# A change to a kernel

A Trainium2 kernel in raw Bass. Each change is traced through the code before it is run; then its result is given, and at the end why.

## The inputs

From the reference program:

~~~python
kernel_name = 'mk_macaron_d2_jaxref_r8_0b451f'
~~~

The reference program's inputs, by name, type and shape:

~~~text
L0_attn_x: float32 [4, 1024, 128]
L0_attn_w_qkv: float32 [384, 128]
L0_attn_b_qkv: float32 [384]
L0_attn_w_proj: float32 [128, 128]
L0_attn_b_proj: float32 [128]
L0_ffn_router_w: float32 [8, 128]
L0_ffn_w_gate: float32 [8, 256, 128]
L0_ffn_w_up: float32 [8, 256, 128]
L0_ffn_w_down: float32 [8, 128, 256]
L1_attn_Wq: float32 [16, 128, 8]
L1_attn_Wk: float32 [16, 128, 8]
L1_attn_Wv: float32 [16, 128, 8]
L1_attn_gn_weight: float32 [128]
L1_attn_gn_bias: float32 [128]
L1_attn_Wout: float32 [128, 128]
L1_ffn_w_gate: float32 [352, 128]
L1_ffn_w_up: float32 [352, 128]
L1_ffn_w_down: float32 [128, 352]
~~~

## The kernel

This version passes the check below. Parts that the changes do not touch are left out, as marked.

~~~python
import concourse.bass as bass
from concourse import mybir
from contextlib import ExitStack
F32 = mybir.dt.float32
F32R = mybir.dt.float32r
BF16 = mybir.dt.bfloat16
I32 = mybir.dt.int32
ALU = mybir.AluOpType
ACT = mybir.ActivationFunctionType
AX = mybir.AxisListType
P = 128
BATCH, SEQ, C = 4, 1024, 128
TOKENS = BATCH * SEQ
TILES = TOKENS // P
GT = 4
GROUPS = TILES // GT
GW = GT * P
# ... lines 18 to 23 left out
HEADS, HD = 16, 8
BT = SEQ // P
ATT_SCALE = HD ** -0.5
PARTS = 3
PAIRS = PARTS * PARTS * HD
JH = 4
HG = HEADS // JH
AG = BATCH * HG
SLOTS = 3
INNER, FB = 352, 16
NB_C, NB_I = C // FB, INNER // FB
# ... lines 35 to 39 left out
    def turn(self, base):
        self.base, self.k = base, 0
# ... lines 42 to 45 left out
def stage_sems(ctx, nc, name, sems):
    return {s: ctx.enter_context(nc.semaphore(f"{name}_{s}")) for s in sems.split()}
def macaron(nc, a, out, upto):
    ctx = ExitStack()
    with ctx:
        def sb(name, shape, dt=F32):
            return ctx.enter_context(nc.sbuf_tensor(name, shape, dt))
        x = sb("x", [P, TILES, C])
# ... lines 54 to 61 left out
        xn = sb("xn", [P, 2, GW])
        PS = ctx.enter_context(nc.psum_tensor("PS", [P, 8 * BANK], F32))
# ... lines 64 to 69 left out
        wd = sb("wd", [P, EXPERTS * FCH, C])
        wr = sb("wr", [P, EXPERTS])
        rank = sb("rank", [P, TILES, EXPERTS])
        xT_hi = sb("xT_hi", [P, 2 * GW], F32R)
        xT_lo = sb("xT_lo", [P, 2 * GW], F32R)
        plane = sb("plane", [P, TOKENS])
        xT, V = plane, plane[:, :].rearrange("p (t c) -> p t c", c=C)
# ... lines 77 to 83 left out
        xTf = shared[:, 3072:4096].rearrange("p (n w) -> p n w", n=2)
        parts = shared[:, 0:3072].bitcast(BF16).rearrange("p (u i k w) -> p u i k w", u=2, i=PARTS, k=2)
        O = shared[:, :].rearrange("p (t g c) -> p t g c", t=TILES, g=HG)
        probs = sb("probs", [P, 2, JH, GW])
        wg_raw, wu_raw = (probs[:, k, :, :].rearrange("p j w -> p (j w)") for k in range(2))
        qkf = probs[:, 0, :, :].rearrange("p (u k) w -> p u k w", u=2)
        rest = probs[:, 1, :, :].rearrange("p (u k) w -> p u k w", u=2)
        oT = probs[:, 0, 0:2, :]
        wqkv = sb("wqkv", [P, 3 * C])
        wproj = sb("wproj", [P, C])
        b_qk = sb("b_qk", [P, 2])
        b_v = sb("b_v", [P, C])
        b_proj = sb("b_proj", [P, C])
        ident_b = sb("ident_b", [P, P], BF16)
        qk = sb("qk", [P, SLOTS, 2, JH, SEQ], BF16)
        Vg = sb("Vg", [P, BT, JH, 32])
        OTs = sb("OTs", [P, SEQ])
        neg = sb("neg", [P, JH * BT])
        neg_r = sb("neg_r", [P, 2, JH * BT])
        neg_p = sb("neg_p", [P, PARTS, JH * BT], BF16)
        negT = sb("negT", [PARTS * JH * BT, P], BF16)
        rec = sb("rec", [P, BT, JH])
        space = qk[:, :, :, :, :].rearrange("p s k j w -> p (s k j w)").bitcast(F32)
        taken = [0]
        def carve(n):
            taken[0] += n
            assert taken[0] <= SLOTS * 2 * JH * SEQ // 2
            return space[:, taken[0] - n:taken[0]]
        wguT = sb("wguT", [P, 2 * INNER])
        wdT = sb("wdT", [P, len(CHUNKS), C])
        HW = GT * INNER
        fxn, xq, xqT, tcode, tstep = (carve(GW) for _ in range(5))
        hraw, ft1, ft2, hq = (carve(HW) for _ in range(4))
        hcode, hstep = ft1, ft2
        hqT = carve(len(CHUNKS) * GW).rearrange("p (c w) -> p c w", c=len(CHUNKS))
        tmax, tscale = carve(GT * NB_C), carve(GT * NB_C)
        amax, fscale = carve(GT * NB_I), carve(GT * NB_I)
        assert GT * NB_I >= GU_TILES * NB_C
        fsg = shared[:, 0:3 * INNER].rearrange("p (u w) -> p u w", u=3)
        wgu_raw, wgu_q = hraw[:, 0:GU_TILES * P], hq[:, 0:GU_TILES * P]
        wdn_raw, wdn_q = hqT[:, 0, :][:, 0:INNER], hqT[:, 1, :][:, 0:INNER]
        taken[0] = 0
        rxn, rxT, qd, kd = (carve(2 * P).rearrange("p (u w) -> p u w", u=2) for _ in range(4))
        pj = carve(8 * P).rearrange("p (u w) -> p u w", u=2)
        kT, vs = pj[:, :, P:2 * P], pj[:, :, 3 * P:4 * P]
        qm, vm = (carve(2 * JH * P).rearrange("p (u j w) -> p u j w", u=2, j=JH) for _ in range(2))
        rtmp, state = carve(P), carve(P)
        ro, cn = carve(2 * SEQ), carve(SEQ)
        rst = carve(12).rearrange("p (a k) -> p a k", k=3)
        moments, gm, gvar, grstd = carve(2), carve(4), carve(1), carve(1)
        pd = shared[:, 0:HG * JH * P].rearrange("p (g j l) -> p g j l", g=HG, j=JH)
        kconst = probs[:, :, :, :].rearrange("p a j w -> p (a j w)")
        at = [0]
        def const(n):
            at[0] += n
            return kconst[:, at[0] - n:at[0]]
        k_decay, k_row, k_col = const(HEADS * P), const(JH), const(JH * C).rearrange("p (j c) -> p j c", j=JH)
        k_qd, k_kd, k_blk, k_avg, k_g128 = const(P), const(C), const(C), const(C), const(1)
        wret = sb("wret", [P, 3 * C])
        wout = sb("wout", [P, C])
        gn = sb("gn", [P, 2])
        ld = stage_sems(ctx, nc, "ld", "fp4 ret wret x_first x_half x_rest w wd small ident half att ones ident_b whi wlo stored")
        ln = stage_sems(ctx, nc, "ln", "stats link rstd")
        moe = {n: stage_sems(ctx, nc, f"moe{n}", "xn xT_ps xTf xT hi lo logit_ps logits shifted exped gu silu0 silu h y x_acc")
               for n in (0, 2)}
        att = stage_sems(ctx, nc, "att", "xn xT_ps xTf qk_ps qkf_half qkv qkf rest1 part2 parts V to_dram loaded filled read neg_step "
                    "neg_p neg_rows scoredT exped pad Vg pv evac rec on oT_ps oT proj biased added")
        fw = stage_sems(ctx, nc, "fw", "zero q t_ps t")
        ffn = stage_sems(ctx, nc, "ffn", "link t_inv t_over t_exp t_step t_code xq xT_ps xT gu silu0 silu h "
                    "h_inv h_over h_exp h_step h_code hq hT_ps hT y added")
# ... lines 154 to 160 stand in the diff
            if not isinstance(value, int) or value > 0:
                eng.wait_ge(sem, value)
        def more(g, ahead=1):
            return not isinstance(g, int) or g + ahead < GROUPS
        def later(g, first):
            return not isinstance(g, int) or g >= first
        def rolled(eng, turn):
            turn(0, 0)
            turn(1, 1)
            with eng.Fori(2, GROUPS - 3, 2) as g0:
                turn(g0, 0)
                turn(g0 + 1, 1)
            turn(GROUPS - 2, 0)
            turn(GROUPS - 1, 1)
        def ln_stats(dve, g):
            for j in range(GT):
                last = dve.bn_stats(stats[:, g * GT + j, :], x[:, g * GT + j, :])
            last.then_inc(ln["stats"], 1)
        LN_LINKS = 6
        def ln_finish(pool, n, g):
            link = Chain(pool, ln["link"])
            link.turn((n * GROUPS + g) * LN_LINKS)
            st = stats[:, bass.ds(g * GT, GT), :]
            tt = pool.tensor_tensor
            pool.wait_ge(ln["stats"], n * GROUPS + g + 1)
            tt(ln_a[:, :], st[:, :, 1], st[:, :, 4], ALU.add)
            tt(ln_b[:, :], st[:, :, 1], st[:, :, 4], ALU.subtract)
            link(tt(ln_c[:, :], st[:, :, 2], st[:, :, 5], ALU.add))
            tt(mean[:, bass.ds(g * GT, GT)], ln_a[:, :], ln_half[:, :], ALU.mult)
# ... lines 190 to 194 left out
            last = tt(rstd[:, bass.ds(g * GT, GT)], ln_c[:, :], neg_half[:, 0:GT], ALU.pow)
            last.then_inc(ln["rstd"], 1)
            pool.wait_ge(ln["rstd"], n * GROUPS + g + 1)
        def normalise(dve, dst, n, g, done):
            t = g * GT
            dve.wait_ge(ln["rstd"], n * GROUPS + g + 1)
            for j in range(GT):
                last = dve.tensor_scalar(dst[:, j * P:(j + 1) * P], x[:, t + j, :], mean[:, bass.ds(t + j, 1)],
                                         rstd[:, bass.ds(t + j, 1)], ALU.subtract, ALU.mult)
            last.then_inc(done, 1)
        def moe_pe(pe, n):
            s = moe[n]
            def transposes(g, u):
                pe.wait_ge(s["xn"], g + 1)
                wait(pe, s["xT"], g - 1)
                for j in range(GT):
                    last = pe.transpose(bank(6 + u)[:, j * P:(j + 1) * P], xn[:, u, j * P:(j + 1) * P], ident[:, :])
                last.then_inc(s["xT_ps"], 1)
            def logits(g, u):
                if more(g):
                    transposes(g + 1, 1 - u)
                pe.wait_ge(s["xTf"], g + 1)
                wait(pe, s["logits"], g - 1)
                for j in range(GT):
                    last = pe.matmul(bank(4 + u)[:, j * EXPERTS:(j + 1) * EXPERTS], xTf[:, u, j * P:(j + 1) * P],
# ... lines 220 to 222 left out
            rolled(pe, logits)
            def gate_up(g, e, ready):
                for f in range(FCH):
                    w = slice((e * FCH + f) * P, (e * FCH + f + 1) * P)
                    if ready is not None:
                        pe.wait_ge(s["h"], ready + f)
                    for lhs_hi, lhs_lo, b in ((wg_hi, wg_lo, f), (wu_hi, wu_lo, 2 + f)):
                        hi, lo = (t[:, bass.ds(g % 2 * GW, GW)] for t in (xT_hi, xT_lo))
# ... lines 231 to 244 left out
            def group(g, last_group):
# ... lines 246 to 258 left out
            group(0, False)
            with pe.Fori(1, GROUPS - 1) as g:
                group(g, False)
            group(GROUPS - 1, True)
        def moe_act(act, n):
            s = moe[n]
            def copy(g, u):
                act.wait_ge(s["xT_ps"], g + 1)
                wait(act, s["logit_ps"], g - 1)
                act.activation(xTf[:, u, :], bank(6 + u), ACT.Copy).then_inc(s["xTf"], 1)
                act.activation(xT[:, bass.ds(g * GW, GW)], bank(6 + u), ACT.Copy).then_inc(s["xT"], 1)
            rolled(act, copy)
            if n == 0:
                act.wait_ge(ld["w"], 32)
                act.activation(wg_hi[:, :], wg_raw, ACT.Copy).then_inc(ld["whi"], 1)
                act.activation(wu_hi[:, :], wu_raw, ACT.Copy).then_inc(ld["whi"], 1)
# ... lines 275 to 277 left out
            def high(g):
                act.wait_ge(s["xT"], g + 1)
                act.activation(xT_hi[:, bass.ds(g % 2 * GW, GW)], xT[:, bass.ds(g * GW, GW)], ACT.Copy).then_inc(s["hi"], 1)
            def group(g, last_group):
# ... lines 282 to 292 left out
            group(0, False)
            with act.Fori(1, GROUPS - 1) as g:
                group(g, False)
            group(GROUPS - 1, True)
        def moe_pool(pool, n):
            s = moe[n]
            if n == 0:
                with pool.Fori(0, GROUPS) as g:
# ... lines 301 to 304 left out
            def low(g):
                pool.wait_ge(s["hi"], g + 1)
                pool.tensor_tensor(xT_lo[:, bass.ds(g % 2 * GW, GW)], xT[:, bass.ds(g * GW, GW)],
                                   xT_hi[:, bass.ds(g % 2 * GW, GW)].bitcast(F32), ALU.subtract).then_inc(s["lo"], 1)
            low(0)
            low(1)
            if n == 0:
                pool.wait_ge(s["lo"], 2)
                pool.memset(qk[64:P, :, :, :, :].rearrange("p s k j w -> p (s k j w)").bitcast(I32), 0x3F803F80).then_inc(ld["ones"], 1)
                pool.wait_ge(ld["ones"], 1)
            with pool.Fori(2, GROUPS) as g:
# ... lines 316 to 319 left out
        def route(dve, chain, s):
            def b(v):
                return v[:, :].unsqueeze(2).to_broadcast([P, TILES, EXPERTS])
            S, G, T0, T1, T2, T3 = scores, gates, rt[0], rt[1], rt[2], rt[3]
            m, mult, top = rv[0], rv[1], rv[2]
            src = S
            for k in range(2):
                tt = lambda o, i0, i1, op: chain(dve.tensor_tensor(o, i0, i1, op))
                chain(dve.tensor_reduce(m[:, :], src[:, :, :], AX.X, ALU.max))
# ... lines 329 to 332 left out
                dve.tensor_tensor(T0[:, :, :], src[:, :, :], b(m), ALU.subtract).then_inc(s["shifted"], 1)
# ... lines 334 to 337 left out
                tt(T2[:, :, :], src[:, :, :], b(m), ALU.is_equal)
# ... lines 339 to 341 left out
                if k == 0:
# ... lines 343 to 346 left out
                    src = T1
# ... lines 348 to 351 left out
        def moe_dve(dve, chain, n, beside=iter(())):
            s = moe[n]
            def tokens(g, u):
                wait(dve, s["xT_ps"], g - 1)
                normalise(dve, xn[:, u, :], n, g, s["xn"])
            def logits(g, u):
# ... lines 358 to 360 left out
                dve.tensor_copy(scores[:, bass.ds(g * GT, GT), :],
# ... lines 362 to 365 left out
            rolled(dve, logits)
# ... lines 367 to 373 left out
            def add(g, e):
# ... lines 375 to 382 left out
                if e == 0 and later(g, 1):
                    ln_stats(dve, g - 1)
            def group(g, last_group):
                for e in range(EXPERTS):
# ... lines 387 to 391 left out
                    if isinstance(g, int):
# ... lines 393 to 395 left out
            group(0, False)
            with dve.Fori(1, GROUPS - 1) as g:
                group(g, False)
            group(GROUPS - 1, True)
# ... lines 400 to 402 left out
        NS = JH * BT
# ... lines 404 to 411 left out
        PLACE = {use: place for place, use in enumerate(USES)}
        PER_TURN = len(USES)
        assert PER_TURN % 2 == 0
        def use_number(i, use):
            at = PLACE[use]
            if isinstance(i, int) and i < 2:
                missing = i + (1 if at > PLACE["OT"] else 0)
            else:
                missing = 2
            if isinstance(i, int) and i == AG - 1 and use == "negT":
                missing += 2 * (NEG_STEP - (STEPS - LEAD))
            if isinstance(i, int) and i >= AG:
                return LEAD_TILES + PER_TURN * AG - 2 - LEAD_TILES + (i - AG)
            return LEAD_TILES + PER_TURN * i + at - missing
        def use_bank(i, use):
            even = use_number(i if isinstance(i, int) else 2, use) % 2 == 0
            return 0 if even else 2
        def att_prep_pe(pe):
            s = att
            def transposes(g, u):
                pe.wait_ge(s["xn"], g + 1)
                wait(pe, s["xTf"], g - 1)
                for j in range(GT):
                    last = pe.transpose(bank(6 + u)[:, j * P:(j + 1) * P], xn[:, u, j * P:(j + 1) * P], ident[:, :])
                last.then_inc(s["xT_ps"], 1)
            def project(g, u):
                if more(g):
                    transposes(g + 1, 1 - u)
                pe.wait_ge(s["xTf"], g + 1)
                wait(pe, s["qkf"], g - 1)
                wait(pe, s["V"], g - 1)
                for k in range(2):
                    pe.matmul(bank(2 * k + u), wqkv[:, k * C:(k + 1) * C], xTf[:, u, :], start=True, stop=True
                              ).then_inc(s["qk_ps"], 1)
                for j in range(GT):
                    last = pe.matmul(bank(4 + u)[:, j * P:(j + 1) * P], xTf[:, u, j * P:(j + 1) * P],
                                     wqkv[:, 2 * C:3 * C], start=True, stop=True)
                last.then_inc(s["qkv"], 1)
            transposes(0, 0)
            rolled(pe, project)
        def att_prep_act(act):
            s = att
            def copy(g, u):
                act.wait_ge(s["xT_ps"], g + 1)
                wait(act, s["qkv"], g - 1)
                act.activation(xTf[:, u, :], bank(6 + u), ACT.Copy).then_inc(s["xTf"], 1)
            def second(g, u):
                act.wait_ge(s["rest1"], g + 1)
                act.activation(parts[:, u, 1, :, :], rest[:, u, :, :], ACT.Copy).then_inc(s["part2"], 1)
            def turn(g, u):
                if more(g):
                    copy(g + 1, 1 - u)
                wait(act, s["parts"], g - 1)
# ... lines 465 to 475 stand in the diff
        def att_prep_pool(pool):
            s = att
            def turn(g, u):
                pool.wait_ge(s["qkf"], g + 1)
                wait(pool, s["parts"], g - 1)
                pool.tensor_tensor(rest[:, u, :, :], qkf[:, u, :, :], parts[:, u, 0, :, :],
                                   ALU.subtract).then_inc(s["rest1"], 1)
            rolled(pool, turn)
        def att_prep_dve(dve):
            s = att
            def tokens(g, u):
                wait(dve, s["xT_ps"], g - 1)
                normalise(dve, xn[:, u, :], 1, g, s["xn"])
            def third(g, u):
                dve.wait_ge(s["part2"], g + 1)
                dve.tensor_tensor(parts[:, u, 2, :, :], rest[:, u, :, :], parts[:, u, 1, :, :],
                                  ALU.subtract).then_inc(s["parts"], 1)
            def turn(g, u):
                if more(g, 2):
                    tokens(g + 2, u)
                if later(g, 1):
                    third(g - 1, 1 - u)
                dve.wait_ge(s["qkv"], g + 1)
                dve.tensor_tensor(V[:, bass.ds(g * GT, GT), :], bank(4 + u).rearrange("p (t c) -> p t c", c=C),
                                  b_v[:, :].unsqueeze(1).to_broadcast([P, GT, C]), ALU.add).then_inc(s["V"], 1)
            tokens(0, 0)
            tokens(1, 1)
            rolled(dve, turn)
# ... lines 504 to 528 stand in the diff
            def turn(i, more):
                sp.wait_ge(s["loaded"], LOADS * (i + 1))
                if more:
                    wait(sp, s["exped"], 64 * (i - 1))
                    att_load(sp, i + 1)
                sp.wait_ge(s["read"], use_number(i, "negT") + 1)
                for part in range(PARTS):
                    row = PAIRS + part
                    sp.dma_start(qk[row:row + 1, bass.ds(i % SLOTS, 1), 0, :, :].rearrange("r o j (t w) -> r (o j t) w", w=P),
                                 negT[part * NS:(part + 1) * NS, :]).then_inc(s["neg_rows"], 16)
            turn(0, True)
            turn(1, True)
            with sp.Fori(2, AG - 1) as i:
                turn(i, True)
            turn(AG - 1, False)
        def att_pe(pe):
            s = att
            pe.wait_ge(s["V"], GROUPS)
            def score(number, b, group, m):
                j, t, slot = m // BT, m % BT, group % SLOTS
                wait(pe, s["read"], number - 1)
                q = qk[0:PAIRS, bass.ds(slot, 1), 0, j, t * P:(t + 1) * P].rearrange("r o w -> r (o w)")
                for half in range(2):
                    k = qk[0:PAIRS, bass.ds(slot, 1), 1, j, half * GW:(half + 1) * GW].rearrange("r o w -> r (o w)")
                    last = pe.matmul(bank(b + half), q, k, start=True, stop=True)
                last.then_inc(s["filled"], 1)
            def scoreT(r, n, j):
                kt, half, slot = n // 2, n % 2, r % SLOTS
                wait(pe, s["exped"], 64 * r + 4 * n + j - 1)
                k = qk[0:PAIRS + PARTS, bass.ds(slot, 1), 1, j, kt * P:(kt + 1) * P].rearrange("r o w -> r (o w)")
                q = qk[0:PAIRS + PARTS, bass.ds(slot, 1), 0, j, half * GW:(half + 1) * GW].rearrange("r o w -> r (o w)")
                pe.matmul(bank(4 + j % 2), k, q, start=True, stop=True).then_inc(s["scoredT"], 1)
            def values(r, n):
# ... lines 562 to 567 left out
                for j in range(JH):
# ... lines 569 to 571 left out
            def turn(i, first, second, third):
                def tile(m):
                    if m < NS:
                        score(use_number(i, m), use_bank(i, m), i, m)
                    elif not isinstance(i, int) or i + 1 < AG:
                        if m == NS:
                            pe.wait_ge(s["loaded"], LOADS * (i + 2))
                        score(use_number(i, m), use_bank(i, m), i + 1, m - NS)
                for n in range(STEPS):
                    m = LEAD_TILES + 2 * n
                    if second and n == 0:
                        pe.wait_ge(s["neg_rows"], 48 * i)
                    if second:
                        scoreT(i - 1, n, 0)
                        scoreT(i - 1, n, 1)
                    if first and n == NEG_STEP:
                        b = use_bank(i, "negT")
                        pe.wait_ge(s["neg_p"], i + 1)
                        pe.wait_ge(s["read"], use_number(i, "negT") - 1)
                        pe.transpose(bank(b)[0:PARTS * NS, 0:P // 2].bitcast(BF16),
                                     neg_p[:, :, :].rearrange("p i n -> p (i n)"), ident_b[:, :]).then_inc(s["filled"], 1)
                    if first:
                        tile(m)
                    if second:
                        scoreT(i - 1, n, 2)
                    if first:
                        tile(m + 1)
                    if second:
                        scoreT(i - 1, n, 3)
                    if second and n > 0:
                        values(i - 1, n - 1)
                    if third and n == 0:
                        values(i - 2, STEPS - 1)
                    if third and n == OUT_STEP:
                        b = use_bank(i, "OT")
                        pe.wait_ge(s["evac"], 2 * (i - 1))
                        pe.wait_ge(s["read"], use_number(i, "OT") - 1)
                        for t in range(BT):
                            last = pe.transpose(bank(b, 2)[:, t * P:(t + 1) * P], OTs[:, t * P:(t + 1) * P], ident[:, :])
                        last.then_inc(s["filled"], 1)
            pe.wait_ge(s["loaded"], LOADS)
# ... lines 613 to 616 left out
            with pe.Fori(2, AG - 1) as i:
# ... lines 618 to 621 left out
        def att_act(act):
            s = att
# ... lines 624 to 630 left out
            def evacuate(i, half):
                act.wait_ge(s["pv"], STEPS * (i - 2) + STEPS - 1 + half)
                if half == 0:
                    act.wait_ge(s["filled"], use_number(i - 1, "OT") + 1)
                act.activation(OTs[:, half * GW:(half + 1) * GW], bank(6 + half), ACT.Copy).then_inc(s["evac"], 1)
            def turn(i, second, third):
                for n in range(STEPS):
                    if second:
                        exps(i - 1, n, (0, 1))
                    if third and n < 2:
                        evacuate(i, n)
                    if second:
                        exps(i - 1, n, (2, 3))
            turn(1, True, False)
            with act.Fori(2, AG + 1) as i:
                turn(i, True, True)
            turn(AG + 1, False, True)
        def att_dve(dve, chain):
            s = att
            def maximum(number, b, m):
                dve.wait_ge(s["filled"], number + 1)
                dve.tensor_reduce(neg[:, m:m + 1], bank(b, 2), AX.X, ALU.max, negate=True).then_inc(s["read"], 1)
            def output(i, turn):
                dve.wait_ge(s["filled"], use_number(turn, "OT") + 1)
                ot = bank(use_bank(turn, "OT"), 2).rearrange("p (t j c) -> p t j c", j=JH, c=32)
                dve.reciprocal(rec[:, :, :], ot[:, :, :, HD]).then_inc(s["rec"], 1)
                dve.wait_ge(s["rec"], i + 1)
                o = O[:, bass.ds(i // HG * BT, BT), bass.ds(i % HG, 1), :].rearrange("p t o (j d) -> p t (o j) d", d=HD)
                dve.tensor_tensor(o, ot[:, :, :, 0:HD], rec[:, :, :].unsqueeze(3).to_broadcast([P, BT, JH, HD]),
                                  ALU.mult).then_inc(s["read"], 1)
            def split_max(i):
                dve.wait_ge(s["read"], use_number(i, NS - 1) + 1)
# ... lines 663 to 665 left out
                for k, step in enumerate(steps):
                    step().then_inc(s["neg_step"], 1)
                    dve.wait_ge(s["neg_step"], 3 * i + k + 1)
                dve.tensor_tensor(neg_p[:, 2, :], neg_r[:, 0, :], neg_p[:, 1, :], ALU.subtract).then_inc(s["neg_p"], 1)
            def rows(i):
                dve.wait_ge(s["filled"], use_number(i, "negT") + 1)
                wait(dve, s["neg_rows"], 48 * i)
                dve.tensor_copy(negT[:, :], bank(use_bank(i, "negT"))[0:PARTS * NS, 0:P // 2].bitcast(BF16)
                                ).then_inc(s["read"], 1)
            def turn(i, first, third):
                for use in USES:
                    if use == "OT":
                        if third:
                            output(i - 2, i)
                    elif use == "negT":
                        if first:
                            rows(i)
                    elif first and (use < NS or not isinstance(i, int) or i + 1 < AG):
                        maximum(use_number(i, use), use_bank(i, use), use % NS)
                        if use == NS - 1:
                            split_max(i)
# ... lines 687 to 690 left out
            with dve.Fori(2, AG - 1) as i:
# ... lines 692 to 694 left out
            dve.wait_ge(s["read"], use_number(AG, "OT") + 1)
            turn(AG + 1, False, True)
        def att_pool(pool):
            s = att
            pool.memset(Vg[:, :, :, HD:2 * HD], 1.0).then_inc(s["pad"], 1)
            pool.memset(Vg[:, :, :, 2 * HD:32], 0.0).then_inc(s["pad"], 1)
            pool.wait_ge(s["pad"], 2)
            pool.wait_ge(s["V"], GROUPS)
            def fill(r):
                wait(pool, s["pv"], STEPS * r)
                src = V[:, bass.ds(r // HG * BT, BT), bass.ds(r % HG * JH * HD, JH * HD)]
                pool.tensor_copy(Vg[:, :, :, 0:HD], src.rearrange("p t (j d) -> p t j d", d=HD)).then_inc(s["Vg"], 1)
            fill(0)
            with pool.Fori(1, AG) as r:
                fill(r)
        def att_proj_pool(pool):
            with pool.Fori(0, GROUPS) as g:
                ln_finish(pool, 2, g)
        def att_proj_pe(pe):
            s = att
            def transposes(g, u):
                pe.wait_ge(s["on"], g + 1)
                wait(pe, s["oT"], g - 1)
                for j in range(GT):
                    last = pe.transpose(bank(6 + u)[:, j * P:(j + 1) * P], xn[:, u, j * P:(j + 1) * P], ident[:, :])
# ... lines 720 to 730 left out
            rolled(pe, project)
        def att_proj_act(act):
            s = att
            def outputs(g, u):
                act.activation(xn[:, u, :], shared[:, bass.ds(g * GW, GW)], ACT.Copy).then_inc(s["on"], 1)
            def turn(g, u):
                act.wait_ge(s["oT_ps"], g + 1)
                wait(act, s["proj"], g - 1)
                act.activation(oT[:, u, :], bank(6 + u), ACT.Copy).then_inc(s["oT"], 1)
                if more(g, 2):
                    outputs(g + 2, u)
            act.wait_ge(s["read"], use_number(AG + 1, "OT") + 1)
            outputs(0, 0)
            outputs(1, 1)
            rolled(act, turn)
        def att_proj_dve(dve):
            s = att
            biased = probs[:, 1, 0, :]
            def turn(g, u):
                dve.wait_ge(s["proj"], g + 1)
                wait(dve, s["added"], g)
                dve.tensor_tensor(biased.rearrange("p (t c) -> p t c", c=C), bank(4 + u).rearrange("p (t c) -> p t c", c=C),
                                  b_proj[:, :].unsqueeze(1).to_broadcast([P, GT, C]), ALU.add).then_inc(s["biased"], 1)
                if later(g, 1):
                    ln_stats(dve, g - 1)
                dve.wait_ge(s["biased"], g + 1)
                xs = x[:, bass.ds(g * GT, GT), :].rearrange("p t c -> p (t c)")
                dve.tensor_tensor(xs, biased, xs, ALU.add).then_inc(s["added"], 1)
# ... lines 759 to 763 left out
        def fp4(dve, chain, dst, src, amax, scale, t1, t2, nb, last_mul, prescale=1.0):
# ... lines 765 to 833 left out
        def q_over_scale(pool, q, r):
            pool.wait_ge(q["inv"], r + 1)
            pool.tensor_tensor(q_blocks(q["t_code"]), q_blocks(q["src"]), q_wide(q, q["amax"]), ALU.mult).then_inc(q["over"], 1)
# ... lines 837 to 888 left out
            def turn(g):
                link.turn(T_LINKS + (c0 + g) * (T_LINKS + H_LINKS) - (1 if later(g, 1) else 0))
                if more(g):
                    tokens(g + 1)
                if later(g, 1):
                    q_exponent(dve, uq, c0 + g - 1)
                hidden(g, (0, 1))
                if later(g, 1):
                    q_push(dve, link, uq, c0 + g - 1)
                    q_pull(dve, uq)
                if more(g):
                    q_exponent(dve, tq, c0 + g + 1)
                hidden(g, (2, 3))
                if more(g):
                    q_push(dve, link, tq, c0 + g + 1)
                    q_pull(dve, tq)
                if later(g, 2):
                    add(g - 2)
                if n == 3 and later(g, 3):
                    ln_stats(dve, g - 3)
                dve.wait_ge(s["h"], (c0 + g + 1) * GT)
                q_measure(dve, link, uq, c0 + g)
# ... lines 911 to 925 left out
        def ffn_pool(pool, n):
# ... lines 927 to 929 left out
            def turn(g):
                if more(g):
                    q_over_scale(pool, tq, c0 + g + 1)
                if later(g, 1):
                    wait(pool, s["hT_ps"], 3 * (c0 + g - 1))
                    q_times_scale(pool, uq, c0 + g - 1)
                if more(g):
                    pool.wait_ge(s["xT_ps"], c0 + g + 1)
                    q_times_scale(pool, tq, c0 + g + 1)
                q_over_scale(pool, uq, c0 + g)
                if n == 3 and later(g, 3):
                    ln_finish(pool, 4, g - 3)
# ... lines 942 to 949 left out
        def ffn_act(act, n):
# ... lines 951 to 953 left out
            def hiddenT(r, c):
# ... lines 955 to 957 left out
                act.activation(hqT[0:w, c, :], bank(6 + c // 2)[0:w, :], ACT.Copy).then_inc(s["hT"], 1)
            def tokensT(g):
                act.wait_ge(s["xT_ps"], c0 + g + 1)
                wait(act, s["gu"], (c0 + g) * GT)
                act.activation(xqT, bank(7), ACT.Copy).then_inc(s["xT"], 1)
# ... lines 963 to 967 left out
            def turn(g):
                silu(g, (0, 1))
                if later(g, 1):
                    q_rounding_step(act, uq, c0 + g - 1)
                silu(g, (2, 3))
                if more(g):
                    q_rounding_step(act, tq, c0 + g + 1)
                if later(g, 1):
                    hiddenT(g - 1, 0)
                if more(g):
                    tokensT(g + 1)
                if later(g, 1):
                    hiddenT(g - 1, 1)
                    hiddenT(g - 1, 2)
# ... lines 982 to 989 left out
        def ffn_pe(pe, n):
            s = ffn
            c0 = done_groups(n)
            def tokens(g):
# ... lines 994 to 998 left out
                last.then_inc(s["xT_ps"], 1)
# ... lines 1000 to 1026 left out
            def turn(g):
                for j in range(GT - 1):
                    gate_up(g, j)
                if later(g, 2):
                    down(g - 2)
                gate_up(g, GT - 1)
                if later(g, 1):
                    hiddenT(g - 1, 0, more(g))
                if more(g):
                    tokens(g + 1)
                if later(g, 1):
                    hiddenT(g - 1, 1, more(g))
                    hiddenT(g - 1, 2, more(g))
# ... lines 1040 to 1045 left out
        Y_CHUNKS = range(3, 7)
# ... lines 1047 to 1057 left out
        def ret_pe(pe):
            s = ret
            def transposeT(k, u):
                pe.wait_ge(s["xn"], k + 1)
                wait(pe, s["pj"], k - 1)
                pe.transpose(bank(4 + u)[:, 0:P], rxn[:, u, :], ident[:, :]).then_inc(s["xT_ps"], 1)
            def project(k, u):
# ... lines 1065 to 1068 left out
                pe.matmul(o[:, 2 * P:4 * P], rxT[:, u, :], wret[:, C:3 * C], start=True, stop=True).then_inc(s["proj"], 1)
# ... lines 1070 to 1072 left out
            def batch(b, beside, final):
                for c in range(BT):
# ... lines 1075 to 1079 left out
                    for g in range(HG):
                        wait(pe, s["decayed"], HG * k + g - 3)
# ... lines 1082 to 1090 left out
                    for j in range(JH):
                        for g in range(HG):
                            if j == 0:
                                pe.wait_ge(s["decayed"], HG * k + g + 1)
# ... lines 1095 to 1112 left out
            pe.wait_ge(s["state"], BATCH * STATES)
            average(BATCH - 1).then_inc(s["averaged"], 1)
            pe.wait_ge(s["cn"], BATCH)
# ... lines 1116 to 1121 left out
        def ret_act(act):
            s = ret
            def chunk_in(k, u):
                act.wait_ge(s["xT_ps"], k + 1)
                act.activation(rxT[:, u, :], bank(4 + u)[:, 0:P], ACT.Copy).then_inc(s["xT"], 1)
                act.wait_ge(s["proj"], k + 1)
                act.activation(pj[:, u, :], bank(4 + u), ACT.Copy).then_inc(s["pj"], 1)
            def batch(b, beside, final):
                for c in range(BT):
# ... lines 1131 to 1134 left out
                    act.activation(ro[:, bass.ds(outputs_of(b) + c * P, P)], bank(6)[:, 0:P], ACT.Copy).then_inc(s["o"], 1)
# ... lines 1136 to 1157 left out
        def ret_dve(dve, chain):
            s = ret
            own = Chain(dve, s["step"])
            def norm(k, u):
                wait(dve, s["xT_ps"], k - 1)
                dve.tensor_scalar(rxn[:, u, :], x[:, k, :], mean[:, bass.ds(k, 1)], rstd[:, bass.ds(k, 1)],
                                  ALU.subtract, ALU.mult).then_inc(s["xn"], 1)
            def masks(k, u):
                dve.wait_ge(s["pj"], k + 1)
                o = pj[:, u, :]
                wait(dve, s["scoreT"], HG * (k - 1))
# ... lines 1169 to 1173 left out
            def group_moments(b):
                dve.wait_ge(s["o"], (b + 1) * BT)
                dve.wait_ge(s["o_ps"], (b + 1) * BT)
                for half in range(2):
                    last = dve.bn_stats(rst[:, 2 * half:2 * half + 2, :].rearrange("p a k -> p (a k)"),
                                        ro[:, bass.ds(outputs_of(b) + half * GW, GW)])
# ... lines 1180 to 1182 left out
                own(dve.scalar_tensor_tensor(gm[:, :], gm[:, :], SEQ / 4.0, rst[:, :, 2], ALU.mult, ALU.add))
                dve.tensor_reduce(moments[:, 1:2], gm[:, :], AX.X, ALU.add).then_inc(s["moments"], 1)
            def group_variance(b):
                dve.tensor_scalar(gm[:, 0:1], bank(7)[:, 3 * P:3 * P + 1], 0.25, None, ALU.mult)
                own(dve.tensor_scalar(gm[:, 1:2], bank(7)[:, 3 * P + 1:3 * P + 2], 1.0 / SEQ, None, ALU.mult))
# ... lines 1188 to 1190 left out
            def group_affine(b):
# ... lines 1192 to 1195 left out
                dve.tensor_scalar(cn[:, :], ro[:, bass.ds(outputs_of(b), SEQ)], gm[:, 2:3], gm[:, 3:4],
                                  ALU.mult, ALU.add).then_inc(s["cn"], 1)
            def batch(b, beside, final):
                own.turn(b * STATE_LINKS + ((b - 1) * NORM_LINKS if beside else 0))
                for c in range(BT):
# ... lines 1201 to 1206 left out
                    for g in range(HG):
                        dve.wait_ge(s["scoreT"], HG * k + g + 1)
                        dve.tensor_tensor(pd[:, g, :, :].rearrange("p j l -> p (j l)"), bank(g), k_decay[:, g * GW:(g + 1) * GW],
# ... lines 1210 to 1225 left out
                    if beside and c in Y_CHUNKS:
                        at = c - Y_CHUNKS[0]
                        if at == 2:
                            dve.wait_ge(s["added"], len(Y_CHUNKS) * (b - 1) + at)
                        xs = x[:, bass.ds((b - 1) * BT + 2 * at, 2), :].rearrange("p t c -> p (t c)")
                        dve.tensor_tensor(xs, bank(7)[:, P:3 * P], xs, ALU.add).then_inc(s["added"], 1)
                        if at == 2:
# ... lines 1233 to 1244 left out
            b = BATCH - 1
# ... lines 1246 to 1249 left out
            for half in range(2):
                dve.wait_ge(s["y"], half + 1)
                xs = x[:, bass.ds(b * BT + half * GT, GT), :].rearrange("p t c -> p (t c)")
# ... lines 1253 to 1257 left out
        def _(sp):
# ... lines 1259 to 1266 left out
            sp.dma_start(wqkv[:, :], a["w_qkv"]).then_inc(ld["att"], 16)
            sp.dma_start(wproj[:, :], a["w_proj"]).then_inc(ld["att"], 16)
            sp.dma_start(b_qk[:, :], a["b_qk"]).then_inc(ld["att"], 16)
            sp.dma_start(b_v[:, :], a["b_v"]).then_inc(ld["att"], 16)
            sp.dma_start(b_proj[:, :], a["b_proj"]).then_inc(ld["att"], 16)
            done = (moe[0]["x_acc"], E_LAST + 1)
            if upto >= 2:
                att_prep_sp(sp)
                att_sp(sp)
                done = (att["added"], GROUPS)
            if upto >= 3:
                done = (moe[2]["x_acc"], E_LAST + 1)
            if upto >= 4:
                sp.wait_ge(att["added"], GROUPS)
                sp.wait_ge(fw["zero"], 1)
                full = (GU_TILES - 1) * P
                sp.dma_start(wgu_raw[:, 0:full].rearrange("p (t c) -> p t c", c=C),
                             a["w_gu"][0:full, :].rearrange("(t p) c -> p t c", p=P)).then_inc(ld["fp4"], 16)
                sp.dma_start(wgu_raw[0:2 * INNER - full, full:full + C], a["w_gu"][full:2 * INNER, :]).then_inc(ld["fp4"], 16)
                sp.dma_start(wdn_raw, a["w_dn"]).then_inc(ld["fp4"], 16)
                done = (ffn["added"], GROUPS)
            if upto >= 5:
                sp.dma_start(kconst[:, 0:at[0]], a["ret_const"]).then_inc(ld["ret"], 16)
# ... lines 1290 to 1299 left out
        def _(pool):
            pool.memset(neg_half[:, :], -0.5).then_inc(ld["half"], 1)
            pool.memset(neg_magic[:, :], -MAGIC).then_inc(ld["half"], 1)
            for tile, value in ((ln_half, 0.5), (ln_perc, 1.0 / C), (ln_eps, LN_EPS)):
# ... lines 1304 to 1323 left out
        def _(act):
            moe_act(act, 0)
            if upto >= 2:
                act.wait_ge(ld["att"], 80)
# ... lines 1328 to 1339 left out
        def _(dve):
# ... lines 1341 to 1343 left out
            for name, first, last in (("x_half", 1, GROUPS // 2), ("x_rest", GROUPS // 2, GROUPS)):
                dve.wait_ge(ld[name], 16)
                with dve.Fori(first, last) as g:
# ... lines 1347 to 1368 left out
        def _(pe):
            pe.wait_ge(ld["ident"], 16)
            pe.wait_ge(ld["small"], 32)
            moe_pe(pe, 0)
            if upto >= 2:
                pe.wait_ge(ld["att"], 80)
                pe.wait_ge(ld["ident_b"], 1)
                att_prep_pe(pe)
                att_pe(pe)
                att_proj_pe(pe)
            if upto >= 3:
                moe_pe(pe, 2)
            if upto >= 4:
                fp4_weights_pe(pe)
                pe.wait_ge(fw["t"], 2)
                ffn_pe(pe, 3)
            if upto >= 5:
                pe.wait_ge(ld["ret"], 32)
                pe.wait_ge(ld["wret"], 32)
                ret_pe(pe)
            if upto >= 6:
                ffn_pe(pe, 5)
def kernel(UPTO=6, **inputs):
    import numpy as np
    import concourse.bacc as bacc
    from concourse import mybir as _mybir
    from concourse.bass_utils import run_bass_kernel_spmd as run
# ... lines 1396 to 1401 stand in the diff
        "w_gate": arr("L0_ffn_w_gate").transpose(2, 0, 1).reshape(C, EXPERTS * FFN),
        "w_up": arr("L0_ffn_w_up").transpose(2, 0, 1).reshape(C, EXPERTS * FFN),
# ... lines 1404 to 1412 stand in the diff
    gamma = np.array([1.0 - 2.0 ** (-5 - n // 2) for n in range(HEADS)])
    lane, head = np.arange(P), np.arange(P) // HD
    lag = lane[None, None, :] - lane[:, None, None]
    decay = np.where(lag >= 0, gamma[None, :, None] ** np.maximum(lag, 0), 0.0) * HD ** -0.5
    own = (head[:, None] % JH == np.arange(JH)[None, :]).astype(np.float64)
    same = (head[:, None] == head[None, :]).astype(np.float64)
    arrays["ret_const"] = np.concatenate([
        decay.reshape(P, HEADS * P), own, np.broadcast_to(own.T.reshape(1, JH * C), (P, JH * C)),
        gamma[head][:, None] ** lane[None, :] * HD ** -0.5,
        gamma[head][None, :] ** (P - lane)[:, None],
        same, same / HD, gamma[head][:, None] ** P], axis=1).astype(np.float32)
    arrays["w_gu"] = np.concatenate([arr("L1_ffn_w_gate"), arr("L1_ffn_w_up")])
    arrays["w_dn"] = arr("L1_ffn_w_down")
    arrays["w_ret"] = np.concatenate([arr("L1_attn_" + k).transpose(1, 0, 2).reshape(C, C) for k in ("Wq", "Wk", "Wv")], axis=1)
    arrays["w_out"] = arr("L1_attn_Wout")
    arrays["gn"] = np.stack([arr("L1_attn_gn_weight"), arr("L1_attn_gn_bias")], axis=1)
    arrays = {k: np.ascontiguousarray(v) for k, v in arrays.items()}
    nc = bacc.Bacc("TRN2", target_bir_lowering=False, num_devices=1)
    args = {k: nc.dram_tensor(f"in_{k}", v.shape, _mybir.dt.from_np(v.dtype), kind="ExternalInput").ap()
            for k, v in arrays.items()}
    out = nc.dram_tensor("out", (TOKENS, C), F32, kind="ExternalOutput").ap()
    macaron(nc, args, out, UPTO)
    r = run(nc, [{f"in_{k}": v for k, v in arrays.items()}], core_ids=[0])
    return r.results[0]["out"].reshape(BATCH, SEQ, C)
~~~

## The check

Each version is built for the chip and then run in the instruction-level simulator with its race detector on. The run must end, and the outputs must be finite and agree with the reference within bounds. A version can fail by a data race, a semaphore race, a deadlock, NaN or inf, wrong values, a read of memory that it has not written, or a refusal by the build. The simulator fills memory that was never written with NaN and refuses most reads of bytes that still belong to an earlier tile.

## Change 1, to the kernel above

~~~diff
--- before.py
+++ after.py
@@ -154,7 +154,7 @@
         ret = stage_sems(ctx, nc, "ret", "step xn xT_ps xT proj pj masked vm scoreT decayed state o_ps o update moments "
                     "averaged gvar grstd cn y added")
         dve_step = ctx.enter_context(nc.semaphore("dve_step"))
-        split = nc.dram_tensor("split", (2, PARTS, C, TOKENS), BF16, kind="Internal").ap()
+        split = nc.dram_tensor("split", (2, PARTS, BATCH, C, SEQ), BF16, kind="Internal").ap()
         block = ctx.enter_context(nc.Block())
         E_LAST = GROUPS * EXPERTS
         def wait(eng, sem, value):
@@ -465,11 +465,11 @@
                 for k in range(2):
                     act.wait_ge(s["qk_ps"], 2 * g + k + 1)
                     act.activation(qkf[:, u, k, :], bank(2 * k + u), ACT.Identity, bias=b_qk[:, k:k + 1]).then_inc(s["qkf_half"], 1)
+                if later(g, 1):
+                    second(g - 1, 1 - u)
                 act.wait_ge(s["qkf_half"], 2 * (g + 1))
                 wait(act, s["to_dram"], 32 * (g - 1))
                 act.activation(parts[:, u, 0, :, :], qkf[:, u, :, :], ACT.Copy).then_inc(s["qkf"], 1)
-                if later(g, 1):
-                    second(g - 1, 1 - u)
             copy(0, 0)
             rolled(act, turn)
             second(GROUPS - 1, 1)
@@ -504,25 +504,34 @@
             third(GROUPS - 1, 1)
         def att_prep_sp(sp):
             s = att
-            def turn(g, u):
-                if isinstance(g, int) and g == GROUPS - 2:
-                    sp.wait_ge(s["to_dram"], 32 * (SEQ // GW))
-                    sp.wait_ge(ld["ones"], 1)
-                    att_load(sp, 0)
-                sp.wait_ge(s["parts"], g + 1)
+            def turn(b, u):
+                sp.wait_ge(s["parts"], 2 * b + u + 1)
                 for k in range(2):
-                    sp.dma_start(split[k, :, :, bass.ds(g * GW, GW)].rearrange("i c w -> c i w"),
+                    sp.dma_start(split[k, :, bass.ds(b, 1), :, u * GW:(u + 1) * GW].rearrange("i o c w -> (o c) i w"),
                                  parts[:, u, :, k, :]).then_inc(s["to_dram"], 16)
-            rolled(sp, turn)
+            assert SEQ == 2 * GW
+            turn(0, 0)
+            turn(0, 1)
+            with sp.Fori(1, BATCH - 1) as b:
+                turn(b, 0)
+                turn(b, 1)
+            sp.wait_ge(s["to_dram"], 64)
+            sp.wait_ge(ld["ones"], 1)
+            att_load(sp, 0)
+            turn(BATCH - 1, 0)
+            turn(BATCH - 1, 1)
         def att_load(sp, i):
             slot, b, hg = i % SLOTS, i // HG, i % HG
-            for k in range(2):
-                for n in range(PARTS * PARTS):
-                    part = n // PARTS if k == 0 else n % PARTS
-                    src = split[k, part, bass.ds(hg * JH * HD, JH * HD), bass.ds(b * SEQ, SEQ)]
-                    sp.dma_start(qk[n * HD:(n + 1) * HD, bass.ds(slot, 1), k, :, :].rearrange("d o j w -> d (o j) w"),
-                                 src.rearrange("(j d) w -> d j w", d=HD)).then_inc(att["loaded"], 16)
-        LOADS = 2 * PARTS * PARTS * 16
+            rows = PARTS * HD
+            for n in range(PARTS):
+                at = slice(n * rows, (n + 1) * rows)
+                group = bass.ds(hg * JH * HD, JH * HD)
+                q = split[0, n, bass.ds(b, 1), group, :].rearrange("o (d j) w -> (o d) (j w)", j=JH)
+                sp.dma_start(qk[at, bass.ds(slot, 1), 0, :, :].rearrange("r o j w -> r (o j w)"),
+                             q.unsqueeze(0).to_broadcast([PARTS, HD, JH * SEQ])).then_inc(att["loaded"], 16)
+                k = split[1, :, bass.ds(b, 1), group, :].rearrange("i o (d j) w -> i (o d) (j w)", j=JH)
+                sp.dma_start(qk[at, bass.ds(slot, 1), 1, :, :].rearrange("r o j w -> r (o j w)"), k).then_inc(att["loaded"], 16)
+        LOADS = 2 * PARTS * 16
         def att_sp(sp):
             s = att
             sp.wait_ge(s["to_dram"], 32 * GROUPS)
@@ -1396,6 +1405,8 @@
     def arr(name):
         return np.asarray(inputs[name])
     b_qkv = arr("L0_attn_b_qkv")
+    by_dim = np.arange(C).reshape(HG, JH, HD).transpose(0, 2, 1).reshape(C)
+    order = np.concatenate([by_dim, C + by_dim, 2 * C + np.arange(C)])
     arrays = {
         "x": arr("L0_attn_x").reshape(TOKENS, C),
         "router": arr("L0_ffn_router_w").T,
@@ -1404,9 +1415,9 @@
         "w_down": arr("L0_ffn_w_down").transpose(0, 2, 1).reshape(EXPERTS * FCH, P, C).transpose(1, 0, 2),
         "ident": np.eye(P, dtype=np.float32),
         "rank": np.broadcast_to(np.arange(EXPERTS, 0, -1, dtype=np.float32), (P, TILES, EXPERTS)),
-        "w_qkv": arr("L0_attn_w_qkv").T,
+        "w_qkv": arr("L0_attn_w_qkv")[order].T,
         "w_proj": arr("L0_attn_w_proj").T,
-        "b_qk": b_qkv[0:2 * C].reshape(2, C).T,
+        "b_qk": b_qkv[order[0:2 * C]].reshape(2, C).T,
         "b_v": np.broadcast_to(b_qkv[2 * C:3 * C], (P, C)),
         "b_proj": np.broadcast_to(arr("L0_attn_b_proj"), (P, C)),
     }
~~~

### Trace

1. The diff, hunk by hunk.
 - `split` goes from (2, PARTS, C, TOKENS) to (2, 3, 4, 128, 1024) BF16, the same total size.
 - `att_prep_act.turn`: `second(g - 1, 1 - u)` moves from the end to before the waits on `qkf_half` and `to_dram`.
 - `att_prep_sp`: stores run per batch and half, with `att_load(sp, 0)` between batches 2 and 3.
 - `att_load`: 18 DMAs become 6, and `LOADS` goes from 288 to 96.
 - Host: columns of `w_qkv` and entries of `b_qk` are permuted by `order`.

2. Addressing of the store. Batch b and half u cover tokens b\*1024 + u\*512, which is group 2b+u. The wait is `parts >= 2b+u+1`. For b=0 this is 1 and 2, for b=2 it is 5 and 6, for b=3 it is 7 and 8. The group parity equals u, so `parts[:, u, :, k, :]` is the right half. Source [128,3,512] matches destination `(o c) i w` [128,3,512] with o=1. The addressing is right.

3. Permutation. `by_dim` position hg\*32 + d\*4 + j holds channel hg\*32 + j\*8 + d. The loader splits a group of 32 rows as `(d j)`, so row d gets j=0..3, each a run of 1024. Since C rows are now SEQ long within a batch, `(j w)` is one contiguous run of 4096, 8192 bytes. Position 32+4+2=38 holds channel 32+16+1=49, head 6, dim 1, which is right. V keeps its order through `2 * C + np.arange(C)`. Bias uses `order[0:2 * C]`, the same order.

4. Pairing of parts. Formerly row block n of 9 had q part n//3 and k part n%3. Now outer block n takes q part n three times by a broadcast, and k parts i=0,1,2 in turn. Rows n\*24 + i\*8 + d carry (n, i). All nine pairs are present and rows 0..71 are filled. The repeated elements are only in the source, which the Trainium skill allows for a DMA.

5. Shapes of the loads. The SBUF side is [24, 4096] and the DRAM side is [3, 8, 4096]. Element counts agree, 98304 each. Partitions step in dim 0 of the SBUF pattern, so the destination is legal. The Trainium skill does not say whether the builder insists on equal ranks. No failure is claimed from this.

6. Counts for loads. Six DMAs of 16 give 96 = 2\*3\*16, equal to `LOADS`. `sp.wait_ge(s["loaded"], LOADS * (i + 1))` still comes before `att_load(sp, i + 1)`, so loads of two groups never share the semaphore in flight. Ones rows 64..127 are written before the load through `ld["ones"]`, so rows 64..71 are overwritten in order.

7. The moved `second`: can it deadlock? `second(g-1)` needs `rest1 >= g`. Pool gives it after `qkf >= g`, which ACT posted in turn g-1, and after `parts >= g-2`. DVE reaches that from `second(g-3)`. At g=2 `second(1)` needs rest1=2, which needs qkf=2 from turn 1. Nothing waits on a later instruction, so no cycle.

8. Does `second(g-1)` overwrite `parts[:, 1-u, 1]` too soon? The last user of that slot is group g-3. ACT in turn g-1 already waited for `to_dram >= 32*(g-2)`, meant as groups 0..g-3 stored. That holds as far as that count can be trusted, so the count itself needs a look.

9. Who can increment `to_dram` while ACT waits for 32\*(g-1)? Before the change the order in turn g was: wait `to_dram`, write part 0, then `second(g-1)`. Stores of group g-1 need `parts >= g`, posted by `third(g-1)`, which waits `part2 >= g`, posted by `second(g-1)`. So the stores of g-1 could not start until ACT's wait for 32\*(g-1) had passed, and only groups 0..g-2 could contribute.

10. After the change, take turn g=2, u=0. ACT issues `second(1, 1)`, part2 becomes 2. DVE in its turn 2 runs `third(1, 1)`, parts becomes 2. SP's `turn(0, 1)` passes `parts >= 2` and issues two DMAs of group 1, each +16 on `to_dram`. SP holds no wait on the two DMAs of group 0. ACT meanwhile stands at `wait(act, s["to_dram"], 32)`. Four DMAs, 64 increments, may be in flight, and the wait wants 32 that are meant to be group 0's.

11. Is there a line that closes this? `qkf_half >= 6` concerns ACT's own activations. `wait(act, s["parts"], g - 1)` at 1 says group 0's parts are computed, not stored. DVE's `tokens` and PE's waits do not touch `to_dram`. SP's `turn` waits only on `parts`. None closes it. The middle trip g=4 is alike: the wait of 96 can be met by increments of groups 2 and 3 mixed. The last trip g=7 wants 192 while group 6 can be in flight.

12. Does sharing the SP queue order the increments? The Trainium skill's DMA page says completion is not FIFO per issuing engine, and that two DMAs in flight sharing one semaphore can let a wait pass before the earlier has fully landed. Each engine's +1 from group 1 may come before another engine's +1 from group 0. So the wait can pass with `parts[:, 0, ...]` still being read for group 0, and ACT then overwrites part 0. That data race follows from the semaphore one.

13. The hoisted load. `sp.wait_ge(s["to_dram"], 64)` comes when groups 0..5 are issued, 192 increments. It formerly rested on ACT's exact waits reached through `parts`. Those are now inexact, so this wait is weakened too. The final `32 * GROUPS` wait covers every store and is exact.

14. Weighing. Layout, permutation, pairing and counts hold. The moved `second` removes the order between ACT's `to_dram` wait and the next group's store increments, from g=2 on. Timing may usually hide it, since group g-2 is issued about a turn earlier. A detector working from ordering would report the semaphore first, before any overwrite of `parts`. The forecast is a semaphore race on `to_dram`; the remaining doubt is whether the detector takes DMAs of one queue as ordered.

Verdict before the run: it fails with a semaphore race (chance of passing: 30 in 100).

### Result

The version failed with a semaphore race.

~~~text
SemaphoreRace: SP (I-70) increments semaphore 163:att_to_dram from 32 to 48 and is not ordered after Activation (I-1733)'s wait for it >= 32, which can be met by SP (I-67) (incremented it to 16), SP (I-68) (incremented it to 32) and also by SP (I-68) (incremented it to 32) and this update: on hardware the wait may pass after either.
~~~

## Trying a fix

Step 10 found this: ACT's `to_dram >= 32` counts the stores SP (I-67) and (I-68) of group 0, while SP (I-70), a store of group 1, raises 32 to 48 unordered. The wait must again precede `second(g - 1, 1 - u)`, which can stay hoisted above the part 0 copy.

~~~diff
--- before.py
+++ after.py
@@ -466,8 +466,8 @@
                     act.wait_ge(s["qk_ps"], 2 * g + k + 1)
                     act.activation(qkf[:, u, k, :], bank(2 * k + u), ACT.Identity, bias=b_qk[:, k:k + 1]).then_inc(s["qkf_half"], 1)
+                wait(act, s["to_dram"], 32 * (g - 1))
                 if later(g, 1):
                     second(g - 1, 1 - u)
                 act.wait_ge(s["qkf_half"], 2 * (g + 1))
-                wait(act, s["to_dram"], 32 * (g - 1))
                 act.activation(parts[:, u, 0, :, :], qkf[:, u, :, :], ACT.Copy).then_inc(s["qkf"], 1)
             copy(0, 0)
~~~

Stores of group g-1 need `third(g - 1)`, hence `second(g - 1)`, now after the wait for 32*(g-1). Group 2's increments thus follow the 64 that SP's early load counts. Groups 0..g-2 need only seconds of earlier turns, so no deadlock arises. Counts and space stay unchanged. The remaining risk is a fault in the new loads or channel order that the race hid; their addresses and 96 increments agree, so a pass is likely. Chance of passing: 88 in 100.

The patched version passed the check.

The run confirms that the order is restored and that the new layout and loads agree with the reference; it was not run on a chip. The patch cures the fault. It gives up the overlap of `second` and group g-1's stores with that wait. "The wait must again precede" is too strong: SP waiting for group g-1's increments before issuing group g's stores would also order them.

## Why change 1 failed

The deciding rule is in the Trainium skill's DMA page: two DMAs in flight on one semaphore can satisfy a wait before the earlier has landed, and one issuing queue does not order completions. Before the change, `second` stood after the wait, so group g-1's stores could not start until it had passed. On a chip ACT could overwrite `parts[:, u, 0]` while group 0's store still reads it (not run).

The trace in hindsight. The forecast was right. Step 10 decided it, with the old order from step 9, and both hold. The doubt left in step 14, whether DMAs of one queue count as ordered, is settled for their increments of one semaphore: the message treats these as unordered. Step 13's weakened wait for 64 was not reported. The patched version does not have that fault, since group 2's stores follow ACT's wait for 64 in turn 3. Step 5's doubt about unequal ranks is settled for the build and simulator: the failing version was built and run as far as this race, and the patched version keeps those loads and passes. The overwrite of `parts` in step 12 was not reported.

To carry over. When an instruction is hoisted above a semaphore wait, follow the chain it releases and check whether that chain issues more DMAs that increment the semaphore being waited on. If the wait is meant for earlier DMAs only, the later ones can help meet it, unless something else orders them after the wait or after the increments that it counts.
